# A change to a kernel

A Trainium2 kernel in raw Bass. Each change is traced through the code before it is run; then its result is given, and at the end why.

## The inputs

The reference program's inputs, by name, type and shape:

~~~text
x: float32 [3750, 256]
src: int32 [120000]
dst: int32 [120000]
edge_type_8: int32 [120000]
L0_gnn_conv_weights: float32 [8, 4, 256, 64]
L0_gnn_attn_l: float32 [8, 4, 64]
L0_gnn_attn_r: float32 [8, 4, 64]
L0_gnn_h_bias: float32 [256]
L0_mix_w_qkv: float32 [256, 1536]
L0_mix_w_out: float32 [512, 256]
L0_mix_b_out: float32 [256]
L0_ffn_attention_mask: float32 [8, 1, 1, 512]
L0_ffn_wr: float32 [256, 1]
L0_ffn_br: float32 [1]
L0_ffn_w1: float32 [256, 1024]
L0_ffn_b1: float32 [1024]
L0_ffn_w2: float32 [1024, 256]
L0_ffn_b2: float32 [256]
~~~

## The kernel

This version passes the check below. Parts that the changes do not touch are left out, as marked.

~~~python
import concourse.bass as bass
from concourse import mybir
from contextlib import ExitStack
NODES, DIM = 3750, 256
P = 128
NODE_TILES = -(-NODES // P)
NODES_PAD = NODE_TILES * P
RELS, HEADS, HEAD_DIM = 8, 4, 64
HEAD_COLS = HEAD_DIM + 1
ROW = HEADS * HEAD_COLS
EDGES = 120000
CHUNK_COLS = 15
SLOTS = 3
CHUNK_EDGES = P * CHUNK_COLS
CHUNKS = -(-EDGES // CHUNK_EDGES)
EDGES_PAD = CHUNKS * CHUNK_EDGES
CE = CHUNK_COLS * HEADS
MIX_HEADS, MIX_DIM = 8, 64
INNER = MIX_HEADS * MIX_DIM
HIDDEN = 4 * DIM
HID_TILES = HIDDEN // P
SELECTED = NODES // 2 - 1
GROUP_TILES = 3
GROUPS = NODE_TILES // GROUP_TILES
GROUP_TOKENS = GROUP_TILES * P
ITERS = CHUNKS // SLOTS
KV_ITERS = NODE_TILES // 2
MIX_ITERS = ITERS - KV_ITERS
MIX_TILES = NODE_TILES // MIX_ITERS
SEARCH_ROW = 336
SEARCH_ROWS = EDGES_PAD // SEARCH_ROW
PART_EDGES = EDGES_PAD // P
PIECE = 105
PIECES = PART_EDGES // PIECE
EPS = 1e-5
SLOPE = 0.2
BIG = 1e38
# ... lines 38 to 40 left out
def gps_layer(nc, a, out):
    f32, i32, bf16 = mybir.dt.float32, mybir.dt.int32, mybir.dt.bfloat16
    ALU, ACT, AX = mybir.AluOpType, mybir.ActivationFunctionType, mybir.AxisListType
    ds = bass.ds
    ctx = ExitStack()
    with ctx:
        def sb(name, shape, dt=f32, where=ctx):
            return where.enter_context(nc.sbuf_tensor(name, shape, dt))
        def sem(name):
            return ctx.enter_context(nc.semaphore(name))
        def dram(name, shape):
            return nc.dram_tensor(name, shape, f32, kind="Internal").ap()
# ... lines 53 to 68 left out
        ET = CHUNKS * CHUNK_COLS
# ... lines 70 to 73 left out
        first_run = sb("first_run", [P, ET], bf16)
        last_run = sb("last_run", [P, ET], bf16)
        prev_open = sb("prev_open", [P, CHUNKS])
        next_open = sb("next_open", [P, CHUNKS])
# ... lines 78 to 80 left out
        psum = ctx.enter_context(nc.psum_tensor("psum", [P, 8, 512], f32))
        def tile_of(tensor, t):
            return tensor[:, ds(t, 1), :].rearrange("p o d -> p (o d)")
        def moments(dve, then, lo, hi, eps=EPS):
            b, t, u, m = bn[:, lo:hi], ln_t[:, lo:hi], ln_u[:, lo:hi], ln_mean[:, lo:hi]
            dve.tensor_tensor(t, b[:, :, 1], b[:, :, 4], ALU.subtract)
            dve.tensor_tensor(u, b[:, :, 2], b[:, :, 5], ALU.add)
            then(dve.tensor_tensor(m, b[:, :, 1], b[:, :, 4], ALU.add))
            dve.tensor_scalar(m, m, 0.5, None, ALU.mult)
            then(dve.tensor_tensor(t, t, t, ALU.mult))
            then(dve.tensor_scalar(u, u, 1.0 / DIM, eps, ALU.mult, ALU.add))
            then(dve.scalar_tensor_tensor(u, t, 0.25, u, ALU.mult, ALU.add))
# ... lines 93 to 104 left out
        HALF = NODE_TILES // 2
        LOGITS = RELS * HEADS
        LOGIT_TILES = 6
        X_PARTS = 3
        PART_TILES = NODE_TILES // X_PARTS
        marks = {}
        with ExitStack() as st:
# ... lines 112 to 144 left out
            def _(dve):
                done = [0]
                def then(ins):
                    done[0] += 1
                    ins.then_inc(setup_done, 1)
                    dve.wait_ge(setup_done, done[0])
# ... lines 151 to 164 left out
                def search_rows(h):
                    ts = slice(h * HALF, (h + 1) * HALF)
                    then(dve.tensor_tensor(lower_row, row_first[:].unsqueeze(1).to_broadcast([P, HALF, SEARCH_ROWS]),
                                           node_id[:, ts].unsqueeze(2).to_broadcast([P, HALF, SEARCH_ROWS]), ALU.is_lt))
                    then(dve.tensor_reduce(row_of[:, ts], lower_row, AX.X, ALU.add))
                    then(dve.tensor_scalar(row_of[:, ts], row_of[:, ts], -1.0, 0.0, ALU.add, ALU.max))
                    then(dve.tensor_copy(row_idx[:, ts], row_of[:, ts]))
                    marks["rows %d" % h] = done[0]
# ... lines 173 to 217 left out
                then(dve.tensor_tensor(next_mask[:], dst, after, ALU.is_equal))
                def cols(tile):
                    return tile.rearrange("p (t c) -> p t c", c=CHUNK_COLS)
                for mask, open_, pass_, run, edge, far, order in (
                        (prev_mask, prev_open, prev_pass, first_run, 0, CHUNK_COLS - 1, 1),
                        (next_mask, next_open, next_pass, last_run, CHUNK_COLS - 1, 0, -1)):
                    then(dve.tensor_scalar(open_[:], cols(mask[:])[:, :, edge], -1.0, BIG, ALU.add, ALU.mult))
                    then(dve.memset(cols(mask[:])[:, :, edge], 0.0))
                    then(dve.memset(run_start, 0.0))
                    then(dve.memset(cols(run_start)[:, :, edge], 1.0))
                    then(dve.tensor_tensor_scan(out=run[:, ::order], data0=mask[:, ::order], data1=run_start[:, ::order],
                                                initial=0.0, op0=ALU.mult, op1=ALU.max))
                    then(dve.tensor_scalar(run[:], run[:], -1.0, BIG, ALU.add, ALU.mult))
                    then(dve.tensor_tensor(pass_[:], cols(run[:])[:, :, far], open_[:], ALU.min))
                    then(dve.tensor_scalar(mask[:], mask[:], -1.0, BIG, ALU.add, ALU.mult))
                then(dve.memset(last_block[:], 0))
                then(dve.tensor_single_scalar(last_block[:, 2:CHUNKS + 2], cols(dst)[:, :, CHUNK_COLS - 1],
                                              P.bit_length() - 1, ALU.arith_shift_right))
                marks["edge data"] = done[0]
                dve.wait_ge(start_in, 16)
                then(dve.tensor_copy(carry[:], start[:]))
                for i in range(PIECES):
                    z = i % 2
                    piece = pieces[:, z].rearrange("p (e j) -> p e j", j=LOGITS)
# ... lines 242 to 259 left out
            def _(sp):
# ... lines 261 to 273 left out
                sp.dma_start(runs.rearrange("q (r e) -> q r e", e=PART_EDGES // 3),
                             zeros[:].unsqueeze(1).to_broadcast([P, 3 * LOGITS, PART_EDGES // 3])).then_inc(zeroed, 16)
                sp.wait_ge(setup_done, marks["firsts"])
                sp.dma_start(next_first[0:P - 1, :], first_f[1:P, :]).then_inc(firsts_shifted, 16)
# ... lines 278 to 294 left out
            def _(pool):
                pool.memset(ident[:], 0.0).then_inc(const_ready, 1)
                for tile, pattern, step in ((iota_free, [[1, P]], 0), (block_base, [[P, NODE_TILES + 1]], 0),
                                            (node_id, [[P, NODE_TILES]], 1), (kind_no, [[1, RELS]], 0)):
                    pool.iota(tile[:], pattern=pattern, base=0, channel_multiplier=step,
                              allow_small_or_imprecise_dtypes=True).then_inc(const_ready, 1)
                pool.wait_ge(const_ready, 5)
                pool.affine_select(out=ident[:], in_=ident[:], compare_op=ALU.not_equal, fill=1.0, base=0,
                                   pattern=[[-1, P]], channel_multiplier=1).then_inc(const_ready, 2)
                def gather(out_, table_, idx, rows_, signal):
                    pool.indirect_dma_start(out=out_, out_offset=None, in_=table_,
                                            in_offset=bass.IndirectOffsetOnAxis(ap=idx, axis=0),
                                            bounds_check=rows_ - 1, oob_is_err=True).then_inc(signal, 16)
                for t in range(NODE_TILES):
                    if t % HALF == 0:
# ... lines 310 to 320 left out
            def _(act):
# ... lines 322 to 327 left out
                def norm(t, u):
                    act.wait_ge(xt_psum, t + 1)
                    nc.scalar.activation(xn[:, u], tile_of(x_res, t), ACT.Identity, bias=ln_shift[:, ds(t, 1)],
                                         scale=ln_rstd[:, ds(t, 1)]).then_inc(xn_ready, 1)
                def evacuate(n, u):
                    act.wait_ge(xt_psum, n + 1 + LOGIT_TILES)
                    nc.scalar.copy(xt[:, u], psum[:, u, 0:2 * P].rearrange("p (k n) -> p k n", k=2)).then_inc(xt_ready, 1)
                def logit_tiles(i, ahead=True):
                    for u in range(LOGIT_TILES):
                        evacuate(i * LOGIT_TILES + u, u)
                    for u in range(LOGIT_TILES if ahead else 0):
                        norm((i + 1) * LOGIT_TILES + u, u)
                    act.wait_ge(logit_psum, i + 1)
                    nc.scalar.copy(er_all[:, ds(i * LOGIT_TILES, LOGIT_TILES), :].rearrange("p t j -> p (t j)"),
                                   psum[:, 6, 0:LOGIT_TILES * LOGITS]).then_inc(logit_ready, 1)
# ... lines 343 to 347 left out
                def norm2(t, u):
                    act.wait_ge(xt_psum, t + NODE_TILES + LOGIT_TILES - 1)
                    nc.scalar.activation(xn[:, u], tile_of(x_res, t), ACT.Identity, bias=ln_shift[:, ds(t, 1)],
                                         scale=ln_rstd[:, ds(t, 1)]).then_inc(xn_ready, 1)
                def tile(t, u, ahead):
                    if ahead:
                        norm2(t + 1, 1 - u)
                    act.wait_ge(store[u], (t // 2 if isinstance(t, int) else i_now[0]) * 16 + 16)
                    for r in range(RELS):
                        act.wait_ge(feat_psum, RELS * t + r + 1)
                        nc.scalar.copy(table[:, u, r], psum[:, 2 + r % 4, 0:ROW]).then_inc(feat_ready, 1)
                        if r == RELS // 2 and ahead:
                            evacuate(t + 1 + NODE_TILES, 1 - u)
                    act.wait_ge(feat_ready, RELS * t + RELS + 4)
                    act.dma_start(features.rearrange("(t n r) c -> t n (r c)", r=RELS, n=P)[ds(t, 1)].rearrange("o n c -> (o n) c"),
                                  table[:, u].rearrange("p r c -> p (r c)")).then_inc(store[u], 16)
# ... lines 364 to 375 left out
            def _(pe):
# ... lines 377 to 379 left out
                def transposes(t, u):
                    pe.wait_ge(xn_ready, t + 1)
                    for k in range(2):
                        last = nc.tensor.transpose(psum[:, u, k * P:(k + 1) * P], xn[:, u, k * P:(k + 1) * P], ident[:])
                    last.then_inc(xt_psum, 1)
# ... lines 385 to 395 left out
                def tile(t, u, ahead):
                    pe.wait_ge(xt_ready, t + NODE_TILES + 1)
                    for r in range(RELS):
                        pe.wait_ge(feat_ready, RELS * t + r + 1)
                        for k in range(2):
                            last = nc.tensor.matmul(psum[:, 2 + r % 4, 0:ROW], xt[:, u, k],
                                                    conv[:, k, r * HEADS:(r + 1) * HEADS, :].rearrange("p h c -> p (h c)"),
                                                    start=(k == 0), stop=(k == 1))
                        last.then_inc(feat_psum, 1)
                        if r == RELS // 4 and ahead:
                            transposes(t + 1 + NODE_TILES, 1 - u)
                transposes(NODE_TILES, 0)
                pe.wait_ge(setup_done, marks["src weights"])
                with pe.Fori(0, NODE_TILES // 2 - 1) as i:
                    for u in range(2):
                        tile(i * 2 + u, u, True)
                tile(NODE_TILES - 2, 0, True)
                tile(NODE_TILES - 1, 1, False)
        PREP = 14
        gathered = [sem(f"gathered{u}") for u in range(SLOTS)]
        er_in = [sem(f"er_in{u}") for u in range(SLOTS)]
        idx_staged, chunk_free, chunk_done, prep, er_seen = (sem(n) for n in ("idx_staged", "chunk_free", "chunk_done", "prep", "er_seen"))
        masks_ready, masks_free, masks_psum, tails_psum, masks_copied, carries_psum, exp_ready = sem("masks_ready"), sem("masks_free"), sem("masks_psum"), sem("tails_psum"), sem("masks_copied"), sem("carries_psum"), sem("exp_ready")
        onehot_ready, sums_psum, acc_step = sem("onehot_ready"), sem("sums_psum"), sem("acc_step")
        main_init, mixw_in, bias_in, centred = sem("main_init"), sem("mixw_in"), sem("bias_in"), sem("centred")
        xnb_ready, xtb_psum, xtb_ready, kv_psum = sem("xnb_ready"), sem("xtb_psum"), sem("xtb_ready"), sem("kv_psum")
        squares_ready, v_ready, var_ready, stdb_ready = sem("squares_ready"), sem("v_ready"), sem("var_ready"), sem("stdb_ready")
        rk_ready, k_ready, dots_psum, dots_added = sem("rk_ready"), sem("k_ready"), sem("dots_psum"), sem("dots_added")
        wq_psum, wq_ready, g_psum, g_ready, eff_psum, eff_ready = (sem(n) for n in ("wq_psum", "wq_ready", "g_psum", "g_ready", "eff_psum", "eff_ready"))
        dots_masked, mix_psum, mix_added = sem("dots_masked"), sem("mix_psum"), sem("mix_added")
        PAIRS = MIX_HEADS // 2
        TAILS, SMALL, SUMS, MORE, KEYS, VALUES = 0, 1, 2, 5, 6, 7
        with ExitStack() as st:
            rows = sb("rows", [P, SLOTS, CHUNK_COLS, ROW], f32, st)
            er = sb("er", [P, SLOTS, CHUNK_COLS, HEADS], f32, st)
            idx_now = sb("idx_now", [P, SLOTS, CHUNK_COLS], i32, st)
            onehot = sb("onehot", [P, SLOTS + 1, CHUNK_COLS, P], f32, st)
            e = sb("e", [P, CE], f32, st)
            lin = sb("lin", [P, CE], f32, st)
            mask_f = sb("mask_f", [P, SLOTS, CE], f32, st)
            mask_b = sb("mask_b", [P, SLOTS, CE], f32, st)
            max_f = sb("max_f", [P, CE], f32, st)
            max_b = sb("max_b", [P, CE], f32, st)
            seg_max = sb("seg_max", [P, CE], f32, st)
            reach = sb("reach", [P, CE], f32, st)
            pass_now = sb("pass_now", [P, SLOTS, 2, HEADS], f32, st)
            pass_t = sb("pass_t", [HEADS, 2 * P], f32, st)
            carry_f = sb("carry_f", [HEADS, SLOTS, P + 1], f32, st)
            carry_b = sb("carry_b", [HEADS, P + 1], f32, st)
            from_prev = sb("from_prev", [P, HEADS], f32, st)
            from_next = sb("from_next", [P, HEADS], f32, st)
            ones_row = sb("ones_row", [P, CE], f32, st)
            arg = sb("arg", [P, CE + HEADS], f32, st)
            ex = sb("ex", [P, CE + HEADS], f32, st)
            decay = sb("decay", [1, SLOTS, HEADS], f32, st)
            factor = sb("factor", [P, HEADS], f32, st)
            scaled = sb("scaled", [P, HEADS, HEAD_COLS], f32, st)
            wqkv = sb("wqkv", [P, 2, 3 * INNER], f32, st)
            wout = sb("wout", [P, PAIRS, DIM], f32, st)
            bias = sb("bias", [1, 2, DIM], f32, st)
            bsum = sb("bsum", [1, DIM], f32, st)
            ones_b = sb("ones_b", [1, P], f32, st)
            hmean = sb("hmean", [P, 2, 2 * MIX_HEADS], f32, st)
            xn = sb("xnb", [P, 2, DIM], f32, st)
            xt = sb("xtb", [P, 2, 2, P], f32, st)
            kv_work = sb("kv_work", [P, 6, INNER], f32, st)
# ... lines 462 to 471 left out
            def schedule(each):
                eng, body, between = each
                with eng.Fori(0, KV_ITERS) as i:
                    for u in range(SLOTS):
                        body(i * SLOTS + u, i, u, "kv", True)
                between()
                with eng.Fori(KV_ITERS, ITERS - 1) as i:
                    for u in range(SLOTS):
                        body(i * SLOTS + u, i, u, "mix", True)
                for u in range(SLOTS):
                    body((ITERS - 1) * SLOTS + u, ITERS - 1, u, "mix", u < SLOTS - 1)
            def mix_tiles(i, u):
                for j in range(2 * u, min(2 * u + 2, MIX_TILES)):
                    yield (i - KV_ITERS) * MIX_TILES + j, j % 2
            @block.sync
            def _(sp):
# ... lines 488 to 492 left out
                with sp.Fori(0, ITERS) as i:
                    for u in range(SLOTS):
# ... lines 495 to 497 left out
                        sp.dma_start(er[:, u].rearrange("p c h -> p (c h)"),
                                     by_chunk[ds(t, 1)].rearrange("o p n -> (o p) n")).then_inc(er_in[u], 16)
            @block.gpsimd
            def _(pool):
                pool.sem_inc(chunk_free, SLOTS)
                with pool.Fori(0, ITERS) as i:
                    for u in range(SLOTS):
                        t = i * SLOTS + u
                        pool.wait_ge(chunk_free, t + 1)
                        pool.tensor_copy(idx_now[:, u], feat_idx[:, ds(t * CHUNK_COLS, CHUNK_COLS)]).then_inc(idx_staged, 1)
                        pool.wait_ge(idx_staged, t + 1)
                        pool.sem_inc(staged_seen, 1)
                        for c in range(CHUNK_COLS):
                            pool.indirect_dma_start(out=rows[:, u, c], out_offset=None, in_=features,
                                                    in_offset=bass.IndirectOffsetOnAxis(ap=idx_now[:, u, c:c + 1], axis=0),
                                                    bounds_check=NODES_PAD * RELS - 1, oob_is_err=True).then_inc(gathered[u], 16)
            def hc(tile, n=CE):
                return tile[:, 0:n].rearrange("p (h c) -> p h c", h=HEADS)
            def by_head(edge_data, t):
                return edge_data[:, ds(t * CHUNK_COLS, CHUNK_COLS)].unsqueeze(1).to_broadcast([P, HEADS, CHUNK_COLS])
            @block.vector
            def _(dve):
                dve.memset(acc[:], 0.0).then_inc(main_init, 1)
                dve.memset(carry_f[:], -BIG).then_inc(main_init, 1)
                dve.memset(carry_b[:], -BIG).then_inc(main_init, 1)
                dve.memset(ones_b[:], 1.0).then_inc(main_init, 1)
                dve.memset(dots[:], 0.0).then_inc(main_init, 1)
                dve.memset(dots_diag[:], 0.0).then_inc(main_init, 1)
                dve.memset(kv_work[:], 0.0).then_inc(main_init, 1)
                dve.memset(ones_row[:], 1.0).then_inc(main_init, 1)
                dve.wait_ge(main_init, 8)
                dve.sem_inc(acc_step, 1)
                dve.sem_inc(dots_added, 1)
                dve.wait_ge(mixw_in, 32)
                wkv = [wqkv[:, k, INNER:3 * INNER].rearrange("p (h d) -> p h d", d=MIX_DIM) for k in range(2)]
                for k in range(2):
                    dve.tensor_reduce(hmean[:, k], wkv[k], AX.X, ALU.add).then_inc(centred, 1)
                dve.wait_ge(centred, 2)
                dve.tensor_scalar(hmean[:], hmean[:], 1.0 / MIX_DIM, None, ALU.mult).then_inc(centred, 1)
                dve.wait_ge(centred, 3)
                for k in range(2):
# ... lines 539 to 541 left out
                dve.tensor_tensor(bsum[:], bias[:, 0], bias[:, 1], ALU.add).then_inc(centred, 1)
                def after(t, n):
                    dve.wait_ge(prep, PREP * t + n)
                def front(t, i, u):
                    dve.wait_ge(gathered[u], (i + 1) * 16 * CHUNK_COLS)
                    dve.wait_ge(er_in[u], (i + 1) * 16)
                    dve.tensor_tensor(hc(lin), rows[:, u, :, HEAD_DIM::HEAD_COLS].rearrange("p c h -> p h c"),
                                      er[:, u].rearrange("p c h -> p h c"), ALU.add).then_inc(prep, 2)
                    after(t, 2)
                    dve.scalar_tensor_tensor(e[:], lin[:], SLOPE, lin[:], ALU.mult, ALU.max).then_inc(prep, 1)
                    after(t, 3)
                    dve.wait_ge(masks_ready, t + 1)
                    dve.tensor_tensor_scan(out=max_f[:], data0=mask_f[:, u], data1=e[:], initial=-BIG, op0=ALU.add, op1=ALU.max)
                    dve.tensor_tensor_scan(out=max_b[:, ::-1], data0=mask_b[:, u, ::-1], data1=e[:, ::-1], initial=-BIG,
                                           op0=ALU.add, op1=ALU.max).then_inc(prep, 1)
                    after(t, 4)
                    dve.tensor_tensor(seg_max[:], max_f[:], max_b[:], ALU.max).then_inc(prep, 1)
                def across(t, u):
                    dve.wait_ge(tails_psum, t + 1)
                    dve.tensor_tensor_scan(out=carry_f[:, u, 1:P + 1], data0=pass_t[:, 0:P], data1=psum[0:HEADS, TAILS, 0:P],
                                           initial=carry_f[:, u, 0:1], op0=ALU.add, op1=ALU.max)
                    dve.tensor_tensor_scan(out=carry_b[:, 0:P][:, ::-1], data0=pass_t[:, P:2 * P][:, ::-1],
                                           data1=psum[0:HEADS, TAILS, P:2 * P][:, ::-1],
                                           initial=-BIG, op0=ALU.add, op1=ALU.max).then_inc(prep, 1)
                def numerators(t, u):
                    dve.wait_ge(carries_psum, t + 1)
                    dve.tensor_scalar(from_prev[:], psum[:, SMALL, 0:HEADS], prev_open[:, ds(t, 1)], None, ALU.add)
                    dve.tensor_scalar(from_next[:], psum[:, SMALL, HEADS:2 * HEADS], next_open[:, ds(t, 1)], None, ALU.add).then_inc(prep, 1)
                    after(t, 7)
                    dve.tensor_tensor(hc(reach), by_head(first_run, t),
                                      from_prev[:].unsqueeze(2).to_broadcast([P, HEADS, CHUNK_COLS]), ALU.add)
                    dve.tensor_copy(carry_f[:, (u + 1) % SLOTS, 0:1], carry_f[:, u, P:P + 1]).then_inc(prep, 1)
                    after(t, 8)
                    dve.tensor_tensor(seg_max[:], seg_max[:], reach[:], ALU.max).then_inc(prep, 1)
                    after(t, 9)
                    dve.tensor_tensor(hc(reach), by_head(last_run, t),
                                      from_next[:].unsqueeze(2).to_broadcast([P, HEADS, CHUNK_COLS]), ALU.add).then_inc(prep, 1)
                    after(t, 10)
                    dve.tensor_tensor(seg_max[:], seg_max[:], reach[:], ALU.max).then_inc(prep, 1)
                    after(t, 11)
                    dve.tensor_tensor(arg[:, 0:CE], e[:], seg_max[:], ALU.subtract)
                    dve.tensor_tensor(arg[:, CE:], from_prev[:], hc(seg_max)[:, :, 0], ALU.subtract).then_inc(prep, 1)
                    dve.wait_ge(exp_ready, t + 1)
                    dve.tensor_scalar(decay[:, u], ex[0:1, CE:], -1.0, None, ALU.add).then_inc(prep, 1)
                    row4 = rows[:, u].rearrange("p c (h d) -> p c h d", d=HEAD_COLS)
                    dve.tensor_tensor(row4, row4, hc(ex).rearrange("p h c -> p c h").unsqueeze(3).to_broadcast(
                        [P, CHUNK_COLS, HEADS, HEAD_COLS]), ALU.mult).then_inc(prep, 1)
                first_of = {}
                def blocks(t, u):
                    for j in range(0 if u == 0 else 2, 3):
                        first_of[u + j] = dve.value_load(last_block[P - 1:P, ds(t + j, 1)], min_val=0, max_val=NODE_TILES - 1)
                    return first_of[u], first_of[u + 1], first_of[u + 2]
                def one_hot(z, t, b):
                    dve.scalar_tensor_tensor(onehot[:, z], iota_free[:].unsqueeze(1).to_broadcast([P, CHUNK_COLS, P]),
                                             block_base[:, ds(b, 1)],
                                             dst_f[:, ds(t * CHUNK_COLS, CHUNK_COLS)].unsqueeze(2).to_broadcast([P, CHUNK_COLS, P]),
                                             ALU.add, ALU.is_equal).then_inc(onehot_ready, 1)
                def block_sums(b):
                    return acc[:, ds(b, 1)].rearrange("p o h c -> p (o h) c")
                def add_first(t, u, b):
                    dve.wait_ge(sums_psum, t + b + 1)
                    dve.wait_ge(acc_step, 3 * t + b + 1)
                    dve.tensor_scalar(factor[:], psum[:, SMALL, 16:16 + HEADS], 1.0, None, ALU.add).then_inc(acc_step, 1)
                    dve.wait_ge(acc_step, 3 * t + b + 2)
                    dve.tensor_tensor(scaled[:], block_sums(b), factor[:].unsqueeze(2).to_broadcast([P, HEADS, HEAD_COLS]),
                                      ALU.mult).then_inc(acc_step, 1)
                    dve.wait_ge(acc_step, 3 * t + b + 3)
                    dve.tensor_tensor(block_sums(b), scaled[:], psum[:, SUMS + u, 0:ROW].rearrange("p (h c) -> p h c", h=HEADS),
                                      ALU.add).then_inc(acc_step, 1)
                def add_last(t, first, last):
                    with dve.If(first < last):
                        dve.wait_ge(sums_psum, t + last + 1)
                        dve.tensor_tensor(block_sums(last), block_sums(last),
                                          psum[:, MORE, 0:ROW].rearrange("p (h c) -> p h c", h=HEADS), ALU.add).then_inc(acc_step, 1)
                def kv_variance(k, z):
                    dve.wait_ge(squares_ready, 2 * k + 2)
                    dve.tensor_reduce(kv_var[:], squares.rearrange("p a (h d) -> p (a h) d", d=MIX_DIM), AX.X,
                                      ALU.add).then_inc(var_ready, 1)
                    dve.wait_ge(var_ready, 3 * k + 1)
                    dve.tensor_scalar(kv_var[:], kv_var[:], 1.0 / MIX_DIM, EPS, ALU.mult, ALU.add).then_inc(var_ready, 1)
                    dve.wait_ge(var_ready, 3 * k + 2)
                    dve.tensor_tensor(kv_prod[:], kv_var[:, 0:MIX_HEADS], kv_var[:, MIX_HEADS:], ALU.mult).then_inc(var_ready, 1)
                def kv_scale(k, z):
                    dve.wait_ge(stdb_ready, k + 1)
                    dve.reciprocal(rk[:], rk[:]).then_inc(rk_ready, 1)
                    dve.wait_ge(rk_ready, k + 1)
                    keys = ks[:, z].rearrange("p (h d) -> p h d", d=MIX_DIM)
                    dve.tensor_tensor(keys, keys, rk[:].unsqueeze(2).to_broadcast([P, MIX_HEADS, MIX_DIM]), ALU.mult).then_inc(k_ready, 1)
                def kv_add(n):
                    dve.wait_ge(dots_psum, n + 1)
                    flat_dots = dots[:].rearrange("p a b -> p (a b)")
                    dve.tensor_tensor(flat_dots, flat_dots, psum[:, TAILS, :], ALU.add).then_inc(dots_added, 1)
# ... lines 634 to 637 left out
                def body(t, i, u, phase, more):
                    before, first, last = blocks(t, u)
                    k = i * 2 + u - 1
                    if more:
                        front(t + 1, i + (u + 1) // SLOTS, (u + 1) % SLOTS)
                    add_last(t - 1, before, first)
                    with dve.If(first < last):
                        one_hot(SLOTS, t, first + 1)
                    with dve.If(first + 1 < last):
                        if more:
                            across(t + 1, (u + 1) % SLOTS)
                        add_first(t, u, first)
                        with dve.Fori(first + 2, last + 1) as b:
                            dve.wait_ge(sums_psum, t + b)
                            dve.tensor_tensor(block_sums(b - 1), block_sums(b - 1),
                                              psum[:, MORE, 0:ROW].rearrange("p (h c) -> p h c", h=HEADS), ALU.add).then_inc(acc_step, 1)
                            one_hot(SLOTS, t, b)
                    if more:
                        one_hot((u + 1) % SLOTS, t + 1, last)
                        with dve.If(last < first + 2):
                            across(t + 1, (u + 1) % SLOTS)
                    if phase == "kv" and u:
                        kv_variance(k, u - 1)
                    if more:
                        numerators(t + 1, (u + 1) % SLOTS)
                    with dve.If(last < first + 2):
                        add_first(t, u, first)
                    dve.sem_inc(chunk_done, 1)
                    if phase == "kv" and u:
                        kv_scale(k, u - 1)
                    if phase == "kv" and u != 1:
                        kv_add(i * 2 + u // 2)
                def between():
                    kv_add(NODE_TILES)
                    dve.wait_ge(dots_added, NODE_TILES + 2)
                    for lo in (0, MIX_DIM):
                        dve.tensor_scalar(dots_diag[lo:lo + MIX_DIM, :, lo:lo + MIX_DIM], dots[lo:lo + MIX_DIM, :, lo:lo + MIX_DIM],
                                          1.0 / NODES, None, ALU.mult).then_inc(dots_masked, 1)
                    dve.wait_ge(g_psum, 1)
                    dve.tensor_copy(g.rearrange("p a b -> p (a b)").rearrange("p (a b) -> p a b", a=2), psum[:, KEYS:KEYS + 2, :]).then_inc(g_ready, 1)
                    dve.wait_ge(eff_psum, 1)
                    dve.tensor_copy(eff[:].rearrange("p a b -> p (a b)"), psum[:, TAILS, :]).then_inc(eff_ready, 1)
                def mixed_body(t, i, u, phase, more):
                    body(t, i, u, phase, more)
                    if phase == "mix":
                        pair = list(mix_tiles(i, u))
                        dve.wait_ge(mix_psum, pair[-1][0] + 1)
                        for n, z in pair:
                            dve.tensor_tensor(tile_of(x_res, n), tile_of(x_res, n), psum[:, VALUES, z * DIM:(z + 1) * DIM],
                                              ALU.add).then_inc(mix_added, 1)
# ... lines 688 to 690 left out
            def _(act):
                def norm(n, t, z):
                    act.wait_ge(xtb_psum, n + 1)
                    nc.scalar.activation(xn[:, z], tile_of(x_res, t), ACT.Identity, bias=ln_shift[:, ds(t, 1)],
                                         scale=ln_rstd[:, ds(t, 1)]).then_inc(xnb_ready, 1)
                def evacuate(n, through, z, bank, at):
                    act.wait_ge(xtb_psum, through + 2)
                    nc.scalar.copy(xt[:, z], psum[:, bank, at:at + 2 * P].rearrange("p (k n) -> p k n", k=2)).then_inc(xtb_ready, 1)
                def masks(t, u):
                    nc.scalar.copy(hc(mask_f[:, u]), by_head(prev_mask, t))
                    nc.scalar.copy(hc(mask_b[:, u]), by_head(next_mask, t))
                    nc.scalar.copy(pass_now[:, u, 0], prev_pass[:, ds(t, 1)].to_broadcast([P, HEADS]))
                    nc.scalar.copy(pass_now[:, u, 1], next_pass[:, ds(t, 1)].to_broadcast([P, HEADS])).then_inc(masks_ready, 1)
                def open_masks(t):
                    act.wait_ge(masks_psum, t + 1)
                    nc.scalar.copy(pass_t[:], psum[0:HEADS, TAILS, 2 * P:4 * P]).then_inc(masks_copied, 1)
                def exponentials(t, u):
                    act.wait_ge(prep, PREP * t + 2)
                    act.sem_inc(masks_free, 1)
                    nc.scalar.copy(rows[:, u, :, HEAD_DIM::HEAD_COLS], ones_row[:].rearrange("p (c h) -> p c h", h=HEADS))
                    act.wait_ge(prep, PREP * t + 12)
                    nc.scalar.activation(ex[:], arg[:], ACT.Exp).then_inc(exp_ready, 1)
                act.wait_ge(main_init, 8)
                masks(0, 0)
                open_masks(0)
                masks(1, 1)
                exponentials(0, 0)
                def body(t, i, u, phase, more):
                    k = i * 2 + u
                    ahead = more and (u < SLOTS - 2 or not isinstance(t, int))
                    pair = [(n + NODE_TILES, n, z) for n, z in mix_tiles(i, u)] if phase == "mix" else []
                    if phase == "kv" and u < 2:
# ... lines 723 to 744 left out
                def between():
                    act.wait_ge(wq_psum, 1)
                    nc.scalar.copy(wqt.rearrange("p a k n -> p (a k n)").rearrange("p (b n) -> p b n", b=2),
                                   psum[:, KEYS:KEYS + 2, :]).then_inc(wq_ready, 1)
                schedule((act, body, between))
            @block.tensor
            def _(pe):
# ... lines 752 to 757 left out
                def mask_tails(t, u):
                    pe.wait_ge(masks_ready, t + 1)
                    for j in range(2):
                        last = nc.tensor.matmul(psum[0:HEADS, TAILS, (2 + j) * P:(3 + j) * P], pass_now[:, u, j], ident[:], start=True, stop=True)
                    last.then_inc(masks_psum, 1)
                def tails(t):
                    pe.wait_ge(prep, PREP * t + 4)
                    pe.wait_ge(masks_copied, t + 1)
                    for j, tile in enumerate((hc(max_f)[:, :, CHUNK_COLS - 1], hc(max_b)[:, :, 0])):
                        last = nc.tensor.matmul(psum[0:HEADS, TAILS, j * P:(j + 1) * P], tile, ident[:], start=True, stop=True)
                    last.then_inc(tails_psum, 1)
                def carries(t, u):
                    pe.wait_ge(prep, PREP * t + 6)
                    nc.tensor.matmul(psum[:, SMALL, 0:HEADS], carry_f[:, u, 0:P], ident[0:HEADS, 0:HEADS], start=True, stop=True)
                    nc.tensor.matmul(psum[:, SMALL, HEADS:2 * HEADS], carry_b[:, 1:P + 1], ident[0:HEADS, 0:HEADS],
                                     start=True, stop=True).then_inc(carries_psum, 1)
                def products(n, z):
                    pe.wait_ge(v_ready, n + 1)
                    pe.wait_ge(k_ready, n + 1)
                    for j in range(PAIRS):
                        last = nc.tensor.matmul(psum[:, TAILS, j * P:(j + 1) * P], vs[:, z, j * P:(j + 1) * P],
                                                ks[:, z, j * P:(j + 1) * P], start=True, stop=True)
                    last.then_inc(dots_psum, 1)
                def step(t, u, b, z, bank, between=lambda c: None):
                    pe.wait_ge(onehot_ready, t + b + 1)
                    if z < SLOTS:
                        pe.wait_ge(prep, PREP * t + PREP)
                    for c in range(CHUNK_COLS):
                        last = nc.tensor.matmul(psum[:, bank, 0:ROW], onehot[:, z, c], rows[:, u, c],
                                                start=(c == 0), stop=(c == CHUNK_COLS - 1))
                        between(c)
                    last.then_inc(sums_psum, 1)
                first_of = {}
                mask_tails(0, 0)
# ... lines 792 to 794 left out
                def transposes(n, z, bank, at):
                    pe.wait_ge(xnb_ready, n + 1)
                    for j in range(2):
                        last = nc.tensor.transpose(psum[:, bank, at + j * P:at + (j + 1) * P], xn[:, z, j * P:(j + 1) * P], ident[:])
                    last.then_inc(xtb_psum, 1)
                def body(t, i, u, phase, more):
# ... lines 801 to 806 left out
                    def mix():
                        if pair:
                            pe.wait_ge(mix_added, pair[0][0] + 1)
                        for n, z in pair:
                            pe.wait_ge(xtb_ready, n + NODE_TILES + 1)
                            nc.tensor.matmul(psum[:, VALUES, z * DIM:(z + 1) * DIM], ones_b[:], bsum[:], start=True, stop=False)
                            for half in range(2):
                                last = nc.tensor.matmul(psum[:, VALUES, z * DIM:(z + 1) * DIM], xt[:, z, half], eff[:, half],
                                                        start=False, stop=(half == 1))
                            last.then_inc(mix_psum, 1)
                    def between_products(c):
                        if c == 7:
                            pe.wait_ge(chunk_done, t + 1)
                            nc.tensor.matmul(psum[:, SMALL, 16:16 + HEADS], onehot[0:1, u, 0, :], decay[:, u], start=True, stop=True)
                        if more and c == 0:
                            if phase == "kv" and u != 2:
                                pe.wait_ge(dots_added, i * 2 + u + 1)
                            mask_tails(t + 1, (u + 1) % SLOTS)
                        if more and c == 3:
                            tails(t + 1)
                        if c == 5 and phase == "kv" and u < 2:
                            transposes(k, u, VALUES, 0)
                        if c == 5:
                            for n, z in pair:
                                transposes(n + NODE_TILES, z, KEYS, z * DIM)
                        if more and c == 8:
                            carries(t + 1, (u + 1) % SLOTS)
                        if c == CHUNK_COLS - 4 and phase == "kv" and u != 1:
                            products(i * 2 + u // 2, 1 - u // 2)
                        if c == CHUNK_COLS - 2:
                            mix()
                    step(t, u, first, u, SUMS + u, between_products)
                    with pe.If(first < last_b):
                        with pe.Fori(first + 1, last_b + 1) as b:
                            step(t, u, b, SLOTS, MORE)
                    pe.wait_ge(sums_psum, t + last_b + 1)
                    pe.sem_inc(chunk_free, 1)
                    if phase == "kv" and u < 2:
# ... lines 845 to 877 left out
        LN_PARTS = ((0, GROUP_TILES), (GROUP_TILES, 3 * GROUP_TILES), (3 * GROUP_TILES, NODE_TILES))
        OUT_TILES = 5
        with ExitStack() as st:
# ... lines 881 to 908 left out
                def then(ins):
                    done[0] += 1
                    ins.then_inc(tail_step, 1)
                    dve.wait_ge(tail_step, done[0])
# ... lines 913 to 992 left out
            def _(pool):
                pool.memset(ones[:], 1.0).then_inc(ones_ready, 1)
                pool.memset(lower[:], 1.0).then_inc(ones_ready, 1)
                pool.wait_ge(ones_ready, 2)
                pool.affine_select(out=lower[:], in_=lower[:], compare_op=ALU.is_gt, fill=0.0, base=0,
                                   pattern=[[-1, P]], channel_multiplier=1).then_inc(ones_ready, 1)
            @block.scalar
            def _(act):
                def root(part):
                    lo, hi = LN_PARTS[part]
                    act.wait_ge(tail_step, marks["variance %d" % part])
                    nc.scalar.activation(ln_rstd[:, lo:hi], ln_u[:, lo:hi], ACT.Sqrt).then_inc(ln2_std, 1)
                def stage(g):
                    for j in range(GROUP_TILES):
                        act.wait_ge(xf_psum, GROUP_TILES * g + j + 1)
                        nc.scalar.copy(xf[:, j], tile_of(xn2, g * GROUP_TILES + j)).then_inc(xf_staged, 1)
                def evacuate(g):
                    for j in range(GROUP_TILES):
                        act.wait_ge(xf_psum, GROUP_TILES * g + j + 1 + GROUP_TILES)
                        nc.scalar.copy(xft[:, :, j * P:(j + 1) * P], psum[:, j % 2, 0:2 * P].rearrange("p (k n) -> p k n", k=2)).then_inc(xf_ready, 1)
                def group(g, more=True, part=None):
                    for c in range(HID_TILES):
                        if c == HID_TILES // 2 and part is not None:
# ... lines 1016 to 1041 left out
            def _(pe):
                pe.sem_inc(xf_psum, GROUP_TILES)
                def transposes(g):
                    for j in range(GROUP_TILES):
                        pe.wait_ge(xf_staged, GROUP_TILES * g + j + 1)
                        if j == 2:
                            pe.wait_ge(xf_ready, GROUP_TILES * g + 1)
                        for k in range(2):
                            last = nc.tensor.transpose(psum[:, j % 2, k * P:(k + 1) * P], xf[:, j, k * P:(k + 1) * P], ident[:])
                        last.then_inc(xf_psum, 1)
                def group(g, more=True):
                    pe.wait_ge(xf_ready, GROUP_TILES * g + GROUP_TILES)
                    for c in range(HID_TILES):
# ... lines 1055 to 1077 left out
                pe.wait_ge(tail_step, marks["weight"])
                nc.tensor.matmul(psum[0:NODE_TILES, 7, 0:P], weight[:], ident[:], start=True, stop=True).then_inc(wt_psum, 1)
                with pe.Fori(3, GROUPS - 1) as g:
                    group(g)
                group(GROUPS - 1, False)
def kernel(x, src, dst, edge_type_8, L0_gnn_conv_weights, L0_gnn_attn_l, L0_gnn_attn_r, L0_gnn_h_bias,
# ... lines 1084 to 1088 left out
    def chunks(values, fill):
        padded = np.full(EDGES_PAD, fill, values.dtype)
        padded[:EDGES] = values
        return padded
    def lay(padded):
        return padded.reshape(CHUNKS, P, CHUNK_COLS).transpose(1, 0, 2).reshape(P, -1)
    src, dst, kind = (np.asarray(v) for v in (src, dst, edge_type_8))
    dst_pad = chunks(dst, NODES_PAD - 1)
    before = np.concatenate([np.full(1, -1, dst.dtype), dst_pad[:-1]])
    after = np.concatenate([dst_pad[1:], np.full(1, -1, dst.dtype)])
# ... lines 1099 to 1117 left out
    aps = {k[3:]: nc.dram_tensor(k, v.shape, mybir.dt.from_np(v.dtype), kind="ExternalInput").ap() for k, v in arrays.items()}
    out = nc.dram_tensor("out", (NODES, DIM), mybir.dt.float32, kind="ExternalOutput").ap()
# ... lines 1120 to 1123 left out
~~~

## The check

Each version is built for the chip and then run in the instruction-level simulator with its race detector on. The run must end, and the outputs must be finite and agree with the reference within bounds. A version can fail by a data race, a semaphore race, a deadlock, NaN or inf, wrong values, a read of memory that it has not written, or a refusal by the build. The simulator fills memory that was never written with NaN and refuses most reads of bytes that still belong to an earlier tile. The race detector takes semaphore waits and drains, with what follows from them, as order. Queue order serves between TensorE's matmuls and transposes, except in the row-tile case below; on another engine it does not order a compute instruction's write after an earlier compute instruction's read, whatever the distance. It also counts as data races, when nothing orders them, two engines on one PSUM bank and 32-partition quadrant, reads included; two matmuls from different row tiles of one tiling mode into one bank and quadrant; and two Pool instructions in which different Q7 cores both read or both write the same 16 partitions, the cores being counted from each operand's start partition. A wait on an engine's compute instruction covers its earlier compute instructions. Most reads of SBUF or PSUM bytes last written under another tensor's name are refused, padding included.

## Change 1, to the kernel above

~~~diff
--- before.py
+++ after.py
@@ -229,6 +229,7 @@
                                                 initial=0.0, op0=ALU.mult, op1=ALU.max))
                     then(dve.tensor_scalar(run[:], run[:], -1.0, BIG, ALU.add, ALU.mult))
                     then(dve.tensor_tensor(pass_[:], cols(run[:])[:, :, far], open_[:], ALU.min))
+                    then(dve.tensor_tensor(cols(run[:]), cols(run[:]), open_[:].unsqueeze(2).to_broadcast([P, CHUNKS, CHUNK_COLS]), ALU.min))
                     then(dve.tensor_scalar(mask[:], mask[:], -1.0, BIG, ALU.add, ALU.mult))
                 then(dve.memset(last_block[:], 0))
                 then(dve.tensor_single_scalar(last_block[:, 2:CHUNKS + 2], cols(dst)[:, :, CHUNK_COLS - 1],
@@ -411,12 +412,13 @@
                         tile(i * 2 + u, u, True)
                 tile(NODE_TILES - 2, 0, True)
                 tile(NODE_TILES - 1, 1, False)
-        PREP = 14
+        PREP = 12
         gathered = [sem(f"gathered{u}") for u in range(SLOTS)]
         er_in = [sem(f"er_in{u}") for u in range(SLOTS)]
         idx_staged, chunk_free, chunk_done, prep, er_seen = (sem(n) for n in ("idx_staged", "chunk_free", "chunk_done", "prep", "er_seen"))
-        masks_ready, masks_free, masks_psum, tails_psum, masks_copied, carries_psum, exp_ready = sem("masks_ready"), sem("masks_free"), sem("masks_psum"), sem("tails_psum"), sem("masks_copied"), sem("carries_psum"), sem("exp_ready")
-        onehot_ready, sums_psum, acc_step = sem("onehot_ready"), sem("sums_psum"), sem("acc_step")
+        decay_psum, masks_ready, masks_free, masks_psum, tails_psum, masks_copied, carries_psum, exp_ready = sem("decay_psum"), sem("masks_ready"), sem("masks_free"), sem("masks_psum"), sem("tails_psum"), sem("masks_copied"), sem("carries_psum"), sem("exp_ready")
+        onehot_ready, sums_psum = sem("onehot_ready"), sem("sums_psum")
+        first_step, extra_added = sem("first_step"), sem("extra_added")
         main_init, mixw_in, bias_in, centred = sem("main_init"), sem("mixw_in"), sem("bias_in"), sem("centred")
         xnb_ready, xtb_psum, xtb_ready, kv_psum = sem("xnb_ready"), sem("xtb_psum"), sem("xtb_ready"), sem("kv_psum")
         squares_ready, v_ready, var_ready, stdb_ready = sem("squares_ready"), sem("v_ready"), sem("var_ready"), sem("stdb_ready")
@@ -437,19 +439,18 @@
             max_f = sb("max_f", [P, CE], f32, st)
             max_b = sb("max_b", [P, CE], f32, st)
             seg_max = sb("seg_max", [P, CE], f32, st)
-            reach = sb("reach", [P, CE], f32, st)
+            reach_f = sb("reach_f", [P, CE], f32, st)
+            reach_b = sb("reach_b", [P, CE], f32, st)
             pass_now = sb("pass_now", [P, SLOTS, 2, HEADS], f32, st)
             pass_t = sb("pass_t", [HEADS, 2 * P], f32, st)
             carry_f = sb("carry_f", [HEADS, SLOTS, P + 1], f32, st)
             carry_b = sb("carry_b", [HEADS, P + 1], f32, st)
             from_prev = sb("from_prev", [P, HEADS], f32, st)
-            from_next = sb("from_next", [P, HEADS], f32, st)
             ones_row = sb("ones_row", [P, CE], f32, st)
             arg = sb("arg", [P, CE + HEADS], f32, st)
             ex = sb("ex", [P, CE + HEADS], f32, st)
             decay = sb("decay", [1, SLOTS, HEADS], f32, st)
             factor = sb("factor", [P, HEADS], f32, st)
-            scaled = sb("scaled", [P, HEADS, HEAD_COLS], f32, st)
             wqkv = sb("wqkv", [P, 2, 3 * INNER], f32, st)
             wout = sb("wout", [P, PAIRS, DIM], f32, st)
             bias = sb("bias", [1, 2, DIM], f32, st)
@@ -526,7 +527,8 @@
                 dve.memset(kv_work[:], 0.0).then_inc(main_init, 1)
                 dve.memset(ones_row[:], 1.0).then_inc(main_init, 1)
                 dve.wait_ge(main_init, 8)
-                dve.sem_inc(acc_step, 1)
+                dve.sem_inc(extra_added, 1)
+                dve.sem_inc(first_step, 1)
                 dve.sem_inc(dots_added, 1)
                 dve.wait_ge(mixw_in, 32)
                 wkv = [wqkv[:, k, INNER:3 * INNER].rearrange("p (h d) -> p h d", d=MIX_DIM) for k in range(2)]
@@ -563,22 +565,20 @@
                     dve.tensor_tensor_scan(out=carry_b[:, 0:P][:, ::-1], data0=pass_t[:, P:2 * P][:, ::-1],
                                            data1=psum[0:HEADS, TAILS, P:2 * P][:, ::-1],
                                            initial=-BIG, op0=ALU.add, op1=ALU.max).then_inc(prep, 1)
-                def numerators(t, u):
+                def numerators(t, u, beside=lambda: None):
                     dve.wait_ge(carries_psum, t + 1)
+                    dve.tensor_tensor(hc(reach_f), by_head(first_run, t),
+                                      psum[:, SMALL, 0:HEADS].unsqueeze(2).to_broadcast([P, HEADS, CHUNK_COLS]), ALU.add)
+                    dve.tensor_tensor(hc(reach_b), by_head(last_run, t),
+                                      psum[:, SMALL, HEADS:2 * HEADS].unsqueeze(2).to_broadcast([P, HEADS, CHUNK_COLS]), ALU.add)
                     dve.tensor_scalar(from_prev[:], psum[:, SMALL, 0:HEADS], prev_open[:, ds(t, 1)], None, ALU.add)
-                    dve.tensor_scalar(from_next[:], psum[:, SMALL, HEADS:2 * HEADS], next_open[:, ds(t, 1)], None, ALU.add).then_inc(prep, 1)
+                    beside()
+                    dve.tensor_copy(carry_f[:, (u + 1) % SLOTS, 0:1], carry_f[:, u, P:P + 1]).then_inc(prep, 1)
                     after(t, 7)
-                    dve.tensor_tensor(hc(reach), by_head(first_run, t),
-                                      from_prev[:].unsqueeze(2).to_broadcast([P, HEADS, CHUNK_COLS]), ALU.add)
-                    dve.tensor_copy(carry_f[:, (u + 1) % SLOTS, 0:1], carry_f[:, u, P:P + 1]).then_inc(prep, 1)
+                    dve.tensor_tensor(reach_f[:], reach_f[:], reach_b[:], ALU.max).then_inc(prep, 1)
                     after(t, 8)
-                    dve.tensor_tensor(seg_max[:], seg_max[:], reach[:], ALU.max).then_inc(prep, 1)
+                    dve.tensor_tensor(seg_max[:], seg_max[:], reach_f[:], ALU.max).then_inc(prep, 1)
                     after(t, 9)
-                    dve.tensor_tensor(hc(reach), by_head(last_run, t),
-                                      from_next[:].unsqueeze(2).to_broadcast([P, HEADS, CHUNK_COLS]), ALU.add).then_inc(prep, 1)
-                    after(t, 10)
-                    dve.tensor_tensor(seg_max[:], seg_max[:], reach[:], ALU.max).then_inc(prep, 1)
-                    after(t, 11)
                     dve.tensor_tensor(arg[:, 0:CE], e[:], seg_max[:], ALU.subtract)
                     dve.tensor_tensor(arg[:, CE:], from_prev[:], hc(seg_max)[:, :, 0], ALU.subtract).then_inc(prep, 1)
                     dve.wait_ge(exp_ready, t + 1)
@@ -598,21 +598,24 @@
                                              ALU.add, ALU.is_equal).then_inc(onehot_ready, 1)
                 def block_sums(b):
                     return acc[:, ds(b, 1)].rearrange("p o h c -> p (o h) c")
+                def get_factor(t):
+                    dve.wait_ge(first_step, 2 * t + 1)
+                    dve.wait_ge(decay_psum, t + 1)
+                    dve.tensor_scalar(factor[:], psum[:, SMALL, 16:16 + HEADS], 1.0, None, ALU.add).then_inc(first_step, 1)
                 def add_first(t, u, b):
                     dve.wait_ge(sums_psum, t + b + 1)
-                    dve.wait_ge(acc_step, 3 * t + b + 1)
-                    dve.tensor_scalar(factor[:], psum[:, SMALL, 16:16 + HEADS], 1.0, None, ALU.add).then_inc(acc_step, 1)
-                    dve.wait_ge(acc_step, 3 * t + b + 2)
-                    dve.tensor_tensor(scaled[:], block_sums(b), factor[:].unsqueeze(2).to_broadcast([P, HEADS, HEAD_COLS]),
-                                      ALU.mult).then_inc(acc_step, 1)
-                    dve.wait_ge(acc_step, 3 * t + b + 3)
-                    dve.tensor_tensor(block_sums(b), scaled[:], psum[:, SUMS + u, 0:ROW].rearrange("p (h c) -> p h c", h=HEADS),
-                                      ALU.add).then_inc(acc_step, 1)
+                    dve.wait_ge(first_step, 2 * t + 2)
+                    dve.wait_ge(extra_added, b + 1)
+                    sums = block_sums(b)
+                    for h in range(HEADS):
+                        last = dve.scalar_tensor_tensor(sums[:, h, :], sums[:, h, :], factor[:, h:h + 1],
+                                                        psum[:, SUMS + u, h * HEAD_COLS:(h + 1) * HEAD_COLS], ALU.mult, ALU.add)
+                    last.then_inc(first_step, 1)
                 def add_last(t, first, last):
                     with dve.If(first < last):
                         dve.wait_ge(sums_psum, t + last + 1)
                         dve.tensor_tensor(block_sums(last), block_sums(last),
-                                          psum[:, MORE, 0:ROW].rearrange("p (h c) -> p h c", h=HEADS), ALU.add).then_inc(acc_step, 1)
+                                          psum[:, MORE, 0:ROW].rearrange("p (h c) -> p h c", h=HEADS), ALU.add).then_inc(extra_added, 1)
                 def kv_variance(k, z):
                     dve.wait_ge(squares_ready, 2 * k + 2)
                     dve.tensor_reduce(kv_var[:], squares.rearrange("p a (h d) -> p (a h) d", d=MIX_DIM), AX.X,
@@ -646,11 +649,10 @@
                     with dve.If(first + 1 < last):
                         if more:
                             across(t + 1, (u + 1) % SLOTS)
-                        add_first(t, u, first)
                         with dve.Fori(first + 2, last + 1) as b:
                             dve.wait_ge(sums_psum, t + b)
                             dve.tensor_tensor(block_sums(b - 1), block_sums(b - 1),
-                                              psum[:, MORE, 0:ROW].rearrange("p (h c) -> p h c", h=HEADS), ALU.add).then_inc(acc_step, 1)
+                                              psum[:, MORE, 0:ROW].rearrange("p (h c) -> p h c", h=HEADS), ALU.add).then_inc(extra_added, 1)
                             one_hot(SLOTS, t, b)
                     if more:
                         one_hot((u + 1) % SLOTS, t + 1, last)
@@ -659,9 +661,10 @@
                     if phase == "kv" and u:
                         kv_variance(k, u - 1)
                     if more:
-                        numerators(t + 1, (u + 1) % SLOTS)
-                    with dve.If(last < first + 2):
-                        add_first(t, u, first)
+                        numerators(t + 1, (u + 1) % SLOTS, lambda: get_factor(t))
+                    else:
+                        get_factor(t)
+                    add_first(t, u, first)
                     dve.sem_inc(chunk_done, 1)
                     if phase == "kv" and u:
                         kv_scale(k, u - 1)
@@ -708,7 +711,7 @@
                     act.wait_ge(prep, PREP * t + 2)
                     act.sem_inc(masks_free, 1)
                     nc.scalar.copy(rows[:, u, :, HEAD_DIM::HEAD_COLS], ones_row[:].rearrange("p (c h) -> p c h", h=HEADS))
-                    act.wait_ge(prep, PREP * t + 12)
+                    act.wait_ge(prep, PREP * t + 10)
                     nc.scalar.activation(ex[:], arg[:], ACT.Exp).then_inc(exp_ready, 1)
                 act.wait_ge(main_init, 8)
                 masks(0, 0)
@@ -817,7 +820,8 @@
                     def between_products(c):
                         if c == 7:
                             pe.wait_ge(chunk_done, t + 1)
-                            nc.tensor.matmul(psum[:, SMALL, 16:16 + HEADS], onehot[0:1, u, 0, :], decay[:, u], start=True, stop=True)
+                            nc.tensor.matmul(psum[:, SMALL, 16:16 + HEADS], onehot[0:1, u, 0, :], decay[:, u],
+                                             start=True, stop=True).then_inc(decay_psum, 1)
                         if more and c == 0:
                             if phase == "kv" and u != 2:
                                 pe.wait_ge(dots_added, i * 2 + u + 1)
~~~

### Trace

1. Hunks, in order.
- Setup: one more DVE op clamps `run` (bf16, `first_run`/`last_run`) with `open_` by `min`.
- Names: `PREP` 14 to 12. New semaphores `decay_psum`, `first_step`, `extra_added`; `acc_step` goes.
- Buffers: `reach` becomes `reach_f` and `reach_b`; `from_next` and `scaled` go.
- Init: one increment each for `extra_added` and `first_step`.
- `numerators`: reads SMALL three times, calls `beside()`, then copies the carry; fewer steps.
- `get_factor` splits from `add_first`, which becomes four `scalar_tensor_tensor`.
- `body`: `add_first` leaves the `first + 1 < last` branch and runs once, late.
- ACT waits for `PREP * t + 10`; the decay matmul increments `decay_psum`.

2. Setup op. CHUNKS = 63 and ET = 945, so `cols(run[:])` is [P, 63, 15], and `open_` is [P, 63] broadcast to the same shape. Output and first input have one pattern, both in SBUF. It is inside `then`, as are the earlier writes of `open_` and `run`, so `open_` and `run` are complete before it. `marks["edge data"] = done[0]` is taken later and moves with the extra count. `pass_` reads `run` before the clamp and already has `min` with `open_`.

3. Do the values agree? Before: `first_run + (carry + prev_open)`. Now: `min(first_run, prev_open) + carry`. Both masks 0 gives carry in both. With one or both at -1e38 the new sum is about -1e38 + carry; a carry of -1e38 gives -2e38, inside fp32, and the max drops it. The `last_run` side is alike. `from_prev`, used for the decay argument, still adds `prev_open`. No overflow to inf appears.

4. `prep` counts per chunk: `lin` 2, `e` 3, scans 4, `seg_max` 5, `across` 6, carry copy 7, `reach_f` max 8, `seg_max` 9, `arg` 10, `decay` 11, `row4` 12. This meets `PREP = 12`, ACT's `+ 10`, and PE's `+ 4`, `+ 6` and `+ PREP`. For t = 0 the last is 12; for t = 62 it is 756.

5. Order inside `numerators`. `after(t, 7)` waits on the carry copy, which covers the earlier `reach_f`, `reach_b` and `from_prev` writes. The max at 8 then reads complete data; `after(t, 8)` precedes the `seg_max` update, `after(t, 9)` the two `arg` ops. The copy reads `carry_f[:, u, P:P + 1]` from `across`; `carries_psum >= t + 1` came from a PE matmul that waited for `PREP * t + 6`, so that write is ordered. It writes column 0 of the next slot, which PE last read two chunks earlier.

6. Reuse of the scratch. `reach_b` of chunk t+1 is written after `after(t, 8)` closed its last read, `reach_f` after `after(t, 9)`. `from_prev` and `seg_max` are last read by `arg`; ACT waits for 10 and DVE waits for `exp_ready`, so the next writes are ordered.

7. Operands. The two reach adds take a bf16 SBUF input and one PSUM input and write fp32 SBUF. The PSUM page of the Trainium skill allows a VectorE instruction at most one tensor input from PSUM; that holds here. The `scalar_tensor_tensor` takes acc in SBUF, pointer scalar `factor[:, h:h + 1]` [P, 1], and 65 fp32 columns of PSUM. All start at partition 0, so no quadrant mismatch arises. The slices `sums[:, h, :]` are [P, 65] in place on one pattern, and the four heads are disjoint.

8. Can `get_factor(t)` deadlock inside `numerators(t + 1)`? It waits for `decay_psum >= t + 1`, incremented at c == 7 of PE step t. `numerators(t + 1)` has already waited for `carries_psum >= t + 2`, issued at c == 8, later on the same queue. So the wait is met. On the last chunk, t = 62, `more` is false and the matmul needs `chunk_done >= 63`, the same condition as in the old code; bodies 0 to 61 give 62, and the initial one is in left-out lines (the old `sums_psum` wait in `add_first` needed it equally).

9. Bank SMALL: may DVE read it while PE writes? Between `carries(t + 1)` completing and the decay matmul of t+1, PE has no printed write there. That matmul waits for `chunk_done >= t + 2`, from the end of body t. Before that increment, `after(t, 7)` covered the three reads and `wait_ge(first_step, 2 * t + 2)` the factor read. On t = 62 no carries follow. The window is closed on both sides.

10. `first_step` values. Init 1. t = 0: wait 1, factor makes 2, `add_first` waits 2, last op makes 3. t = 1: waits 3, makes 4, then 5. t = 62: waits 125, then 126, ends 127. The wait at 2t + 1 guards `factor` against overwriting before the earlier reads; it also orders successive read-modify-writes of one block. Only DVE increments it after init.

11. `extra_added` values. Init 1, and each block from 1 up gets one extra add. For first = b, blocks 1 to b have been added by then, the last by `add_last(t - 1, before, first)` at the top of the body, giving b + 1. This matches the wait. With first = 4, last = 7: on entry the count is 5; the Fori handles blocks 5 and 6, making 7; `add_first` needs 5 and passes, touching block 4 alone. Then `add_last` makes 8, and chunk t+1 with first = 7 waits for 8. Nothing races on acc.

12. Does moving `add_first` out of the many-block branch strand PE? The Fori's first wait, `sums_psum >= t + first + 2`, is stronger than the old `t + first + 1` wait. PE step `first` needs `across(t + 1)` for its carries, and that is still issued before the Fori. The MORE steps need only `one_hot(SLOTS, ...)`, issued in the same order as before.

13. Is SUMS + u held until the late read? PE writes that bank again at t + 3, after `prep` reaches `PREP * (t + 3) + PREP`, incremented by DVE instructions behind `add_first(t)`. Meanwhile PE at t+1 uses another SUMS bank. MORE stays protected by `onehot_ready`, issued after each read.

14. Space and leftovers. `reach_b` adds 240 bytes; `scaled` and `from_next` free 1056. Printed lines hold no remaining use of `acc_step`, `scaled`, `reach` or `from_next`. Parts of between, body, group and kernel are left out and are not judged.

15. Weighing: counts, values, waits and banks agree in the first, many-block and last cases. The riskiest new access is the factor read from SMALL in the middle of `numerators`; `dve.wait_ge(carries_psum, t + 1)` before it and `wait_ge(first_step, 2 * t + 2)` after it, ahead of `sem_inc(chunk_done, 1)`, close it. The forecast is a pass.

Verdict before the run: it passes the check (chance of passing: 88 in 100).

### Result

The version passed the check.

## Why change 1 passed

A near version failed with a data race:

~~~text
PsumBankConflict: PSUM bank conflict (core 0): DVE READ(psum) and the earlier PE WRITE(psum) both use PSUM bank 1, partitions 0-31, and nothing orders them: the earlier instruction is PE instruction #684 and engine DVE is only synchronized with PE instructions through #681.
Prior Instruction I-4860 :  PE Matmult out=[dt.float32@psum_set+516:[[4096, 128], [1, 4]]] in=[dt.float32@ident_set:[[128, 4], [1, 4]], dt.float32@carry_b_set+1:[[129, 4], [1, 128]]] start_tensor_calc=True stop_tensor_calc=True tile_size=(32, 128) tile_position=(0, 0)  update:S[carries_psum]++1
[cut]
~~~

From that version to this one (the hunks that bear on the fault; 3 others are left out):

~~~diff
--- before.py
+++ after.py
@@ -564,5 +566,5 @@
                                            data1=psum[0:HEADS, TAILS, P:2 * P][:, ::-1],
                                            initial=-BIG, op0=ALU.add, op1=ALU.max).then_inc(prep, 1)
-                def numerators(t, u):
+                def numerators(t, u, beside=lambda: None):
                     dve.wait_ge(carries_psum, t + 1)
                     dve.tensor_tensor(hc(reach_f), by_head(first_run, t),
@@ -571,4 +573,5 @@
                                       psum[:, SMALL, HEADS:2 * HEADS].unsqueeze(2).to_broadcast([P, HEADS, CHUNK_COLS]), ALU.add)
                     dve.tensor_scalar(from_prev[:], psum[:, SMALL, 0:HEADS], prev_open[:, ds(t, 1)], None, ALU.add)
+                    beside()
                     dve.tensor_copy(carry_f[:, (u + 1) % SLOTS, 0:1], carry_f[:, u, P:P + 1]).then_inc(prep, 1)
                     after(t, 7)
@@ -646,23 +650,20 @@
                         if more:
                             across(t + 1, (u + 1) % SLOTS)
-                        get_factor(t, first)
-                        add_first(t, u, first)
                         with dve.Fori(first + 2, last + 1) as b:
                             dve.wait_ge(sums_psum, t + b)
                             dve.tensor_tensor(block_sums(b - 1), block_sums(b - 1),
-                                              psum[:, MORE, 0:ROW].rearrange("p (h c) -> p h c", h=HEADS), ALU.add).then_inc(acc_step, 1)
+                                              psum[:, MORE, 0:ROW].rearrange("p (h c) -> p h c", h=HEADS), ALU.add).then_inc(extra_added, 1)
                             one_hot(SLOTS, t, b)
                     if more:
                         one_hot((u + 1) % SLOTS, t + 1, last)
-                    with dve.If(last < first + 2):
-                        if more:
+                        with dve.If(last < first + 2):
                             across(t + 1, (u + 1) % SLOTS)
-                        get_factor(t, first)
                     if phase == "kv" and u:
                         kv_variance(k, u - 1)
                     if more:
-                        numerators(t + 1, (u + 1) % SLOTS)
-                    with dve.If(last < first + 2):
-                        add_first(t, u, first)
+                        numerators(t + 1, (u + 1) % SLOTS, lambda: get_factor(t))
+                    else:
+                        get_factor(t)
+                    add_first(t, u, first)
                     dve.sem_inc(chunk_done, 1)
                     if phase == "kv" and u:
~~~

The riskiest place is the read of `psum[:, SMALL, 16:16 + HEADS]` in `get_factor`. Its `decay_psum` wait covers PE only through the matmul at `c == 7`. At `c == 8` PE runs `carries(t + 1, ...)`, two more writes into bank 1.

The near version called `get_factor(t, first)` before `numerators`, with no wait on those writes. Its message names the second one: `carry_b` into `psum_set+516`, which is bank 1, column 4, with `update:S[carries_psum]++1`. The gap from PE #681 to #684 fits the decay matmul, the `c == 8` sum matmul and the two carries (a likely count, since #681 is not named).

Here `beside()` runs `get_factor(t)` behind `dve.wait_ge(carries_psum, t + 1)` of `numerators(t + 1, ...)`, whose value is t + 2 for the chunk in hand, so both carries are complete. PE's next printed write to SMALL is the decay matmul of t + 1, held by `chunk_done`, which DVE increments after `add_first` has waited for the factor. The last chunk has no carries. The kernel before the change was protected by `sums_psum >= t + b + 1` ahead of the factor read.

The deciding rule is the check's: two engines on one bank and quadrant need an order, reads included. The PSUM page of the Trainium skill gives the same collision on trn2. The simulator pass does not settle the chip; it was not run there.

The trace in hindsight. The forecast was right. Steps 8 and 9 decided it: step 8 places the factor read behind `carries_psum >= t + 2`, and step 9 bounds the window in SMALL. Step 9 has one wrong index: "`after(t, 7)` covered the three reads"; inside body t the call is `numerators(t + 1, ...)`, so the wait is `after(t + 1, 7)`. The other counts hold: `prep` ends at 756, `first_step` at 127, `extra_added` goes 5, 7, 8, and 1056 bytes are freed. Step 8 rested on the unprinted initial `chunk_done` increment; the pass settles that it suffices in this run. Step 9 rested on printed SMALL writes only.

To carry over. When a PSUM read moves from behind a wait on a whole matmul group to one on a single matmul inside it, list what PE issues next into the same bank and find the wait that covers those writes.
